# Splitting the first x tile on ScalarE by the queue that loads it, with a semaphore of its own for two of its sequences

A Trainium2 kernel in raw Bass, reviewed for correctness before it was run.

## The reference

~~~python
import numpy as np
import jax
import jax.numpy as jnp
def _softmax(x, axis=-1):
    return jax.nn.softmax(x, axis=axis)
def _gelu(x):
    return jax.nn.gelu(x, approximate=True)
def _silu(x):
    return jax.nn.silu(x)
def _sigmoid(x):
    return jax.nn.sigmoid(x)
def _layernorm(x, axis=-1, eps=1e-05):
    m = jnp.mean(x, axis=axis, keepdims=True)
    v = jnp.var(x, axis=axis, keepdims=True)
    return (x - m) / jnp.sqrt(v + eps)
def _scatter_add(tgt, idx, src, axis=0):
    return tgt.at[idx].add(src)
def _segment_sum(src, seg, n):
    return jax.ops.segment_sum(src, seg, n)
kernel_name = 'mk_cond_resid_d1_seqx_r8_a8d91d'
def setup_inputs(seed: int=0):
    np.random.seed(seed)
    _w = jnp.asarray
    def _rec_inputs():
        import jax
        import jax.numpy as jnp
        _rk = jax.random.key(seed)
        x = -0.000125 + 0.9999 * jax.random.normal(jax.random.fold_in(_rk, 1), (128, 32, 512), jnp.float32)
        _lenS = 32 - jax.random.randint(jax.random.fold_in(_rk, 7), (128,), 0, max(1, 32 // 4) + 1, jnp.int32)
        _lenS2 = 32 - jax.random.randint(jax.random.fold_in(_rk, 8), (128,), 0, max(1, 32 // 4) + 1, jnp.int32)
        itok_B_3_7 = jax.random.randint(jax.random.fold_in(_rk, 11), (128,), 3, 8, jnp.int32)
        return (x, itok_B_3_7)
    x, itok_B_3_7 = _rec_inputs()
    def _L0_cond_setup():
        import jax, jax.numpy as jnp
        import numpy as np
        MAX_LORAS, OUT, IN = (8, 512, 512)
        B, S = (4, 256)
        key = jax.random.key(seed)
        k1, k2, k3 = jax.random.split(key, 3)
        x = jax.random.normal(k1, (B, S, IN), dtype=jnp.float32)
        weight = jax.random.normal(k2, (MAX_LORAS, OUT, IN), dtype=jnp.float32) * 0.02
        adapter_ids = jax.random.randint(k3, (B,), 0, MAX_LORAS, dtype=jnp.int32)
        return {'x': x, 'weight': weight, 'adapter_ids': adapter_ids}
    _L0_cond_all = _L0_cond_setup()
    _L0_cond_in = {k: v for k, v in _L0_cond_all.items() if k in ('weight',)}
    del _L0_cond_all
    return {'x': x, 'itok_B_3_7': itok_B_3_7, 'L0_cond_weight': _L0_cond_in['weight']}
def reference(x, itok_B_3_7, L0_cond_weight):
    import jax
    import jax.numpy as jnp
    def _L0_cond_ref(x, weight, adapter_ids):
        import jax, jax.numpy as jnp
        import numpy as np
        MAX_LORAS, OUT, IN = (8, 512, 512)
        B, S = (4, 256)
        w = weight[adapter_ids]
        return jnp.einsum('bsi,boi->bso', x, w)
    x = x + _L0_cond_ref(x, L0_cond_weight, itok_B_3_7)
    return x
_drawn_inputs = setup_inputs
def setup_inputs(seed=0):
    import zlib
    import numpy as np
    out = dict(_drawn_inputs(seed))
    spreads = {}
    factors = {}
    for name, (base, spread) in spreads.items():
        noise = np.random.default_rng([zlib.crc32(name.encode()), seed]).standard_normal(out[name].shape)
        drawn = base * np.exp(spread * noise) if base else spread * noise
        out[name] = jnp.asarray(drawn.astype(out[name].dtype))
    for name, factor in factors.items():
        out[name] = (out[name] * factor).astype(out[name].dtype)
    return out
~~~

## The kernel before

This version passed the check below.

~~~python
from contextlib import ExitStack
import numpy as np
import concourse.bass as bass
from concourse import mybir
from concourse.alu_op_type import AluOpType as ALU
B, S, D, ADAPTERS = 128, 32, 512, 8
P = 128
SEQS = P // S
MIN_TILES = B // SEQS
FIRST_TILES = 2
MAX_TILES = FIRST_TILES + (B + (ADAPTERS - 1) * (SEQS - 1)) // SEQS
SLOTS = SEQS * MAX_TILES
CHUNKS = D // P
W_PITCH = D + 64
X_BUFS = 10
XT_BUFS = 4
W_BUFS = 2
NEEDED_FROM = (0, 2, 7, 11, 15, 20, 24, 28)
OUT_BANKS = 4
OUT_BUFS = 8
LEAD = XT_BUFS
TAIL_FROM = 31
PAIR = 2
NEXT_SLOTS = 6 * SEQS
FIRST_ADAPTER = ADAPTERS - 1
FIRST_KEY = 2048
POOL_TILE = 3
WARM = 2 * P
WARM_UPS = (8, 1, 7, 3, 6)
FIRST_ORDER = (("hi", "hi", 0), ("hi", "lo", 0), ("hi", "hi", 1), ("hi", "lo", 1), ("hi", "hi", 2), ("lo", "hi", 0),
               ("lo", "hi", 1), ("lo", "hi", 2), ("hi", "lo", 2), ("hi", "hi", 3), ("lo", "hi", 3), ("hi", "lo", 3))
NO_ROW = B * S
TAIL_SLOTS = SLOTS - SEQS * TAIL_FROM
KEY = ADAPTERS
MAX_KEY = B * KEY + ADAPTERS - 1 + FIRST_KEY
IN_TABLE = "the table is written from slots that the program has counted itself, all below this bound"
def routed_adapter_kernel(nc, x_t, ids, w_t, out):
    f32, f32r, bf16, i32 = (mybir.dt.float32, mybir.dt.float32r, mybir.dt.bfloat16, mybir.dt.int32)
    COPY = mybir.ActivationFunctionType.Copy
    SP_ENGINE, ACT_ENGINE, POOL_ENGINE = mybir.EngineType.SP, mybir.EngineType.Activation, mybir.EngineType.Pool
    out_rows = out.rearrange("b s d -> (b s) d")
    ctx = ExitStack()
    with ctx:
        def sb(name, shape, dt):
            return ctx.enter_context(nc.sbuf_tensor(name, shape, dt))
        def ps(name, shape, dt):
            return ctx.enter_context(nc.psum_tensor(name, shape, dt))
        def sem(name):
            return ctx.enter_context(nc.semaphore(name))
        w_hi = sb("w_hi", [P, ADAPTERS, CHUNKS, D], f32r)
        w_lo = sb("w_lo", [P, ADAPTERS, CHUNKS, D], f32r)
        w_raw = [sb(f"w_raw{n}", [P, CHUNKS, D], f32) for n in range(W_BUFS)]
        x_raw = [sb(f"x_raw{n}", [P, SEQS, CHUNKS, S], f32) for n in range(X_BUFS)]
        xt_hi = [sb(f"xt_hi{n}", [P, CHUNKS, SEQS, S], f32r) for n in range(XT_BUFS)]
        xt_lo = [sb(f"xt_lo{n}", [P, CHUNKS, SEQS, S], f32r) for n in range(XT_BUFS)]
        out_tile = [sb(f"out_tile{n}", [P, D], f32) for n in range(OUT_BUFS)]
        row_of = sb("row_of", [P, MAX_TILES], i32)
        at_of = sb("at_of", [1, SLOTS], i32)
        spare = sb("spare", [1, TAIL_SLOTS], f32)
        seq_to = sb("seq_to", [1, TAIL_SLOTS], i32)
        rank_of_tile = sb("rank_of_tile", [1, MAX_TILES], i32)
        tile_count = sb("tile_count", [1, 1], i32)
        tail_count = sb("tail_count", [1, 1], i32)
        identity = sb("identity", [P, CHUNKS, P], f32)
        earlier = sb("earlier", [P, P], bf16)
        ones = nc.const_aps.tensor(1.0, [P, WARM], bf16)
        own_weight = sb("own_weight", [P, 2 * ADAPTERS], f32)
        adapter_no = sb("adapter_no", [P, 2 * ADAPTERS], f32)
        ids_row = sb("ids_row", [1, B], i32)
        from_end = sb("from_end", [1, B], f32)
        first_from_end = sb("first_from_end", [1, B], f32)
        first_at = sb("first_at", [1, FIRST_TILES * SEQS], i32)
        sum_base = sb("sum_base", [1, 2 * ADAPTERS], bf16)
        least_tiles = sb("least_tiles", [P, ADAPTERS], f32)
        place_no = sb("place_no", [P, SLOTS], f32)
        to_end = sb("to_end", [P, P], bf16)
        row_in_seq = sb("row_in_seq", [P, 1], i32)
        row_base = sb("row_base", [P, 1], f32)
        ids_bf = sb("ids_bf", [1, B], bf16)
        own = sb("own", [P, 2 * ADAPTERS], bf16)
        tiles_i = sb("tiles_i", [P, ADAPTERS], i32)
        sorted_key = sb("sorted_key", [1, ADAPTERS], i32)
        masked = sb("masked", [P, ADAPTERS], f32)
        own_key = sb("own_key", [P, 1], f32)
        own_rank = sb("own_rank", [P, 1], f32)
        own_rank_b = sb("own_rank_b", [P, 1], bf16)
        first_tile = sb("first_tile", [P, 1], f32)
        place = sb("place", [P, 1], f32)
        in_slot = sb("in_slot", [P, SLOTS], bf16)
        tiles_f = sb("tiles_f", [1, 1], f32)
        warm = sb("warm", [1, 1], f32)
        out_ps = [ps(f"out_ps{n}", [P, D], f32) for n in range(OUT_BANKS)]
        earlier_ps = ps("earlier_ps", [P, ADAPTERS + 1], f32)
        slot_ps = ps("slot_ps", [P, SLOTS], f32)
        rank_ps = ps("rank_ps", [1, MAX_TILES], f32)
        warm_ps = ps("warm_ps", [P, WARM], f32)
        count_ps = out_ps[OUT_BANKS - 1]
        sums, keys, counts = (count_ps[:, 0:2 * ADAPTERS], count_ps[:, 0:ADAPTERS], count_ps[:, ADAPTERS:2 * ADAPTERS])
        is_own = own[:, ADAPTERS:2 * ADAPTERS]
        ids_ps = earlier_ps[:, ADAPTERS:ADAPTERS + 1]
        ids_row_loaded = sem("ids_row_loaded")
        ids_cast = sem("ids_cast")
        ids_turned = sem("ids_turned")
        constants_ready = sem("constants_ready")
        identity_clean = sem("identity_clean")
        own_ready = sem("own_ready")
        first_found = sem("first_found")
        earlier_counted = sem("earlier_counted")
        counts_ready = sem("counts_ready")
        ranks_ready = sem("ranks_ready")
        slots_ready = sem("slots_ready")
        slots_summed = sem("slots_summed")
        seqs_ready = sem("seqs_ready")
        rows_ready = sem("rows_ready")
        tables_ready = sem("tables_ready")
        route_step = sem("route_step")
        x_loaded = [sem(f"x_loaded{n}") for n in range(X_BUFS)]
        pool_x_loaded = sem("pool_x_loaded")
        w0_loaded = [sem(f"w0_loaded{c}") for c in range(CHUNKS)]
        w1_loaded = [sem(f"w1_loaded{c}") for c in range(CHUNKS)]
        w_loaded = [sem(f"w_loaded{n}") for n in range(W_BUFS)]
        x0_half_ready = sem("x0_half_ready")
        x_hi_ready = sem("x_hi_ready")
        x_lo_ready = sem("x_lo_ready")
        w0_plus_one = sem("w0_plus_one")
        w_plus_one = sem("w_plus_one")
        w_hi_ready = sem("w_hi_ready")
        w_lo_ready = sem("w_lo_ready")
        product_ready = sem("product_ready")
        out_copied = sem("out_copied")
        stored = [sem(f"stored{n}") for n in range(OUT_BUFS)]
        tail_stored = sem("tail_stored")
        all_stored = sem("all_stored")
        CONSTANTS = {"from_end": 1, "adapter_no": 2, "own_weight": 4, "earlier": 7, "sum_base": 8, "to_end": 9, "place_no": 10,
                     "least_tiles": 12, "row_in_seq": 13, "identity": 14}
        def load_rank_0(eng, chunks):
            for c in chunks:
                eng.dma_start(w_raw[0][:, c, :], w_t[FIRST_ADAPTER, c, :, 0:D]).then_inc(w0_loaded[c], 16)
        def wait_w_loaded(eng, rank, c):
            if rank == 0:
                eng.wait_ge(w0_loaded[c], 16)
            elif rank == 1:
                eng.wait_ge(w1_loaded[c], 16)
            else:
                eng.wait_ge(w_loaded[rank % W_BUFS], 16 * (rank // W_BUFS))
        def weight_steps(t):
            if t == NEEDED_FROM[1] - 1:
                return [(1, c) for c in range(CHUNKS)]
            return [(j, c) for j in range(2, ADAPTERS) for c in range(CHUNKS) if t == NEEDED_FROM[j] - 2 + c // 2]
        def weight_loads(t):
            return [j for j in range(2, ADAPTERS) if t == NEEDED_FROM[j] - 5]
        def add_one(eng, j, chunks):
            diagonal = w_raw[j % W_BUFS][:, :, :].rearrange("p c (k o) -> p (c k) o", o=P)[
                :, chunks.start * (CHUNKS + 1):(chunks.stop - 1) * (CHUNKS + 1) + 1:CHUNKS + 1, :]
            return eng.tensor_tensor(diagonal, diagonal, identity[:, chunks, :], ALU.add)
        def values_of(engine, table, columns, highest):
            _, values = nc.values_load_multi_w_load_instructions(
                table[0:1, columns], engines=[engine], min_val=0, max_val=highest,
                skip_runtime_bounds_check_because=IN_TABLE)
            return values
        def load_x(eng, n, m, b, loaded=None):
            eng.dma_start(x_raw[n][:, m, :, :], x_t[bass.ds(b, 1), :, :, :].rearrange("b p c r -> (b p) c r")
                          ).then_inc(x_loaded[n] if loaded is None else loaded, 16)
        def store(eng, n, m, b):
            eng.dma_start(out[bass.ds(b, 1), :, :].rearrange("b s d -> (b s) d"),
                          out_tile[n][S * m:S * m + S, :]).then_inc(tail_stored, 16)
        def conditional(eng, t, tiles):
            return eng.If(tiles > t)
        block = ctx.enter_context(nc.Block())
        @block.sync
        def _(sp):
            sp.dma_start(ids_row[:, :], ids.rearrange("(o b) -> o b", o=1)).then_inc(ids_row_loaded, 16)
            load_rank_0(sp, (1, 3))
            def load_tile(t, values):
                n = t % X_BUFS
                if t >= X_BUFS:
                    sp.wait_ge(x_lo_ready, t - X_BUFS + 1)
                for m, b in enumerate(values):
                    load_x(sp, n, m, b)
            def load_pair(t):
                values = values_of(SP_ENGINE, at_of, slice(SEQS * t, SEQS * (t + PAIR)), B)
                for i in range(PAIR):
                    load_tile(t + i, values[SEQS * i:SEQS * i + SEQS])
            sp.wait_ge(first_found, 1)
            first = values_of(SP_ENGINE, first_at, slice(0, FIRST_TILES * SEQS), B)
            load_tile(0, first[0:2])
            load_tile(1, first[SEQS:2 * SEQS])
            sp.wait_ge(seqs_ready, 1)
            load_tile(2, values_of(SP_ENGINE, at_of, slice(2 * SEQS, 3 * SEQS), B))
            load_pair(4)
            sp.wait_ge(seqs_ready, 2)
            for t in range(NEXT_SLOTS // SEQS, MIN_TILES, PAIR):
                load_pair(t)
            sp.wait_ge(tables_ready, 2)
            tiles = sp.value_load(tile_count[0:1, 0:1], min_val=MIN_TILES, max_val=MAX_TILES)
            for t in range(MIN_TILES, MAX_TILES):
                with conditional(sp, t, tiles):
                    load_tile(t, values_of(SP_ENGINE, at_of, slice(SEQS * t, SEQS * t + SEQS), B))
            tail = values_of(SP_ENGINE, seq_to, slice(0, TAIL_SLOTS // 2), B + TAIL_SLOTS - 1)
            def store_tile(t):
                sp.wait_ge(out_copied, t + 1)
                for m in range(2):
                    store(sp, t % OUT_BUFS, m, tail[2 * (t - TAIL_FROM) + m])
            for t in range(TAIL_FROM, MIN_TILES):
                store_tile(t)
            for t in range(MIN_TILES, MAX_TILES):
                with conditional(sp, t, tiles):
                    store_tile(t)
            tail_tiles = sp.value_load(tail_count[0:1, 0:1], min_val=MIN_TILES - TAIL_FROM, max_val=MAX_TILES - TAIL_FROM)
            sp.wait_ge(tail_stored, tail_tiles * (16 * SEQS))
            sp.sem_inc(all_stored, 1)
        @block.gpsimd
        def _(pool):
            def iota(out_, pattern, base, per_partition):
                nc.gpsimd.iota(out_, pattern, base=base, channel_multiplier=per_partition,
                               allow_small_or_imprecise_dtypes=True).then_inc(constants_ready, 1)
            iota(from_end[:, :], [[-1, B]], B, 0)
            iota(adapter_no[:, :], [[0, 2], [1, ADAPTERS]], 0, 0)
            nc.gpsimd.memset(own_weight[:, 0:ADAPTERS], float(KEY)).then_inc(constants_ready, 1)
            nc.gpsimd.memset(own_weight[:, ADAPTERS:2 * ADAPTERS], 1.0).then_inc(constants_ready, 1)
            iota(sum_base[:, 0:ADAPTERS], [[1, ADAPTERS]], 0, 0)
            nc.gpsimd.memset(sum_base[:, ADAPTERS:2 * ADAPTERS], 1.5).then_inc(constants_ready, 1)
            nc.gpsimd.affine_select(out=earlier[:, :], in_=ones[:, 0:P], compare_op=ALU.is_ge, fill=0.0,
                                    base=-1, pattern=[[1, P]], channel_multiplier=-1).then_inc(constants_ready, 1)
            pool.wait_ge(constants_ready, CONSTANTS["earlier"])
            nc.gpsimd.memset(sum_base[:, FIRST_ADAPTER:FIRST_ADAPTER + 1], float(FIRST_KEY)).then_inc(constants_ready, 1)
            iota(to_end[:, :], [[0, P]], B, -1)
            iota(place_no[:, :], [[1, SLOTS]], 0, 0)
            nc.gpsimd.memset(least_tiles[:, :], 0.0).then_inc(constants_ready, 1)
            pool.wait_ge(constants_ready, CONSTANTS["least_tiles"] - 1)
            nc.gpsimd.memset(least_tiles[:, FIRST_ADAPTER:FIRST_ADAPTER + 1], float(FIRST_TILES)).then_inc(constants_ready, 1)
            nc.gpsimd.iota(row_in_seq[:, :], [[0, 1]], base=0, channel_multiplier=1).then_inc(constants_ready, 1)
            nc.gpsimd.memset(identity[:, :, :], 0.0).then_inc(identity_clean, 1)
            pool.wait_ge(identity_clean, 1)
            nc.gpsimd.affine_select(out=identity[:, :, :], in_=identity[:, :, :], compare_op=ALU.not_equal, fill=1.0,
                                    base=0, pattern=[[0, CHUNKS], [-1, P]], channel_multiplier=1).then_inc(constants_ready, 1)
            pool.wait_ge(constants_ready, CONSTANTS["identity"])
            for c in range(CHUNKS):
                wait_w_loaded(pool, 0, c)
                add_one(nc.gpsimd, 0, slice(c, c + 1)).then_inc(w0_plus_one, 1)
            pool.wait_ge(seqs_ready, 1)
            for m, b in enumerate(values_of(POOL_ENGINE, at_of, slice(POOL_TILE * SEQS, (POOL_TILE + 1) * SEQS), B)):
                load_x(pool, POOL_TILE, m, b, pool_x_loaded)
            pool.wait_ge(rows_ready, 1)
            for t in range(TAIL_FROM):
                n = t % OUT_BUFS
                pool.wait_ge(out_copied, t + 1)
                nc.gpsimd.indirect_dma_start(
                    out=out_rows, out_offset=bass.IndirectOffsetOnAxis(ap=row_of[:, t:t + 1], axis=0),
                    in_=out_tile[n][:, :], in_offset=None,
                    bounds_check=NO_ROW - 1, oob_is_err=False).then_inc(stored[n], 16)
            for n in range(OUT_BUFS):
                pool.wait_ge(stored[n], 16 * ((TAIL_FROM - 1 - n) // OUT_BUFS + 1))
        @block.scalar
        def _(act):
            nc.scalar.activation(warm[:, :], ones[0:1, 0:1], COPY)
            load_rank_0(act, (0, 2))
            act.wait_ge(first_found, 1)
            for m, b in enumerate(values_of(ACT_ENGINE, first_at, slice(2, SEQS), B)):
                load_x(act, 0, m + 2, b)
            def load_rank_1(a, c):
                act.dma_start(w_raw[1][:, c, :], w_t[bass.ds(a, 1), c, :, 0:D].rearrange("a p o -> (a p) o")
                              ).then_inc(w1_loaded[c], 16)
            def load_rank(j):
                n = j % W_BUFS
                k = act.value_load(sorted_key[0:1, j:j + 1], min_val=0, max_val=MAX_KEY)
                act.wait_ge(w_lo_ready, (j - W_BUFS) * CHUNKS + CHUNKS)
                act.dma_start(w_raw[n][:, :, :], w_t[bass.ds(k & (KEY - 1), 1), :, :, 0:D].rearrange("a c p o -> p (a c) o"),
                              cond=k >= KEY, max_dma_last_dim=4 * D).then_inc(w_loaded[n], 16)
            def x_hi_part(t, chunks):
                return nc.scalar.activation(xt_hi[t % XT_BUFS][:, chunks, :, :],
                                            x_raw[t % X_BUFS][:, :, chunks, :].rearrange("p m c r -> p c m r"), COPY)
            def split_x(t):
                if t == POOL_TILE:
                    act.wait_ge(pool_x_loaded, 16 * SEQS)
                else:
                    by_pool = t % X_BUFS == POOL_TILE
                    act.wait_ge(x_loaded[t % X_BUFS], 16 * SEQS * (t // X_BUFS + (not by_pool)))
                if t >= XT_BUFS:
                    act.wait_ge(product_ready, t - XT_BUFS + 1)
                if t == 0:
                    x_hi_part(t, slice(0, CHUNKS // 2)).then_inc(x0_half_ready, 1)
                    x_hi_part(t, slice(CHUNKS // 2, CHUNKS)).then_inc(x_hi_ready, 1)
                else:
                    x_hi_part(t, slice(0, CHUNKS)).then_inc(x_hi_ready, 1)
            def split_weight(j, c):
                if j == 0:
                    act.wait_ge(w0_plus_one, c + 1)
                else:
                    act.wait_ge(w_plus_one, c + 1 if j == 1 else CHUNKS + j - 1)
                nc.scalar.activation(w_hi[:, j, c, :], w_raw[j % W_BUFS][:, c, :], COPY).then_inc(w_hi_ready, 1)
            def copy_out(t):
                n = t % OUT_BUFS
                act.wait_ge(product_ready, t + 1)
                if t >= OUT_BUFS:
                    act.wait_ge(stored[n], 16 * (t // OUT_BUFS))
                nc.scalar.activation(out_tile[n][:, :], out_ps[t % OUT_BANKS][:, :], COPY).then_inc(out_copied, 1)
            def copy_out_and_store(t):
                copy_out(t)
                act.wait_ge(out_copied, t + 1)
                for m in range(2):
                    store(act, t % OUT_BUFS, m + 2, tail[2 * (t - TAIL_FROM) + m])
            split_weight(0, 0)
            split_weight(0, 1)
            split_x(0)
            split_weight(0, 2)
            split_weight(0, 3)
            split_x(1)
            act.wait_ge(ranks_ready, 1)
            second = act.value_load(sorted_key[0:1, 1:2], min_val=0, max_val=MAX_KEY) & (KEY - 1)
            load_rank_1(second, 0)
            split_x(2)
            load_rank_1(second, 1)
            load_rank_1(second, 2)
            split_x(3)
            load_rank_1(second, 3)
            for t in range(MIN_TILES - LEAD):
                copy_out(t)
                split_x(t + LEAD)
                for j, c in weight_steps(t):
                    split_weight(j, c)
                for j in weight_loads(t):
                    load_rank(j)
            act.wait_ge(tables_ready, 2)
            tiles = act.value_load(tile_count[0:1, 0:1], min_val=MIN_TILES, max_val=MAX_TILES)
            tail = values_of(ACT_ENGINE, seq_to, slice(TAIL_SLOTS // 2, TAIL_SLOTS), B + TAIL_SLOTS - 1)
            for t in range(MIN_TILES - LEAD, MAX_TILES):
                if t < TAIL_FROM:
                    copy_out(t)
                elif t < MIN_TILES:
                    copy_out_and_store(t)
                else:
                    with conditional(act, t, tiles):
                        copy_out_and_store(t)
                if t + LEAD < MAX_TILES:
                    with conditional(act, t + LEAD, tiles):
                        split_x(t + LEAD)
        @block.vector
        def _(dve):
            steps = [0]
            def link(ins):
                steps[0] += 1
                ins.then_inc(route_step, 1)
                dve.wait_ge(route_step, steps[0])
            first, rest = slice(FIRST_TILES * SEQS, NEXT_SLOTS), slice(NEXT_SLOTS, SLOTS)
            dve.wait_ge(constants_ready, CONSTANTS["from_end"])
            dve.wait_ge(ids_row_loaded, 16)
            nc.vector.scalar_tensor_tensor(out=first_from_end[:, :], in0=ids_row[:, :], scalar=float(FIRST_ADAPTER),
                                           in1=from_end[:, :], op0=ALU.is_equal, op1=ALU.mult).then_inc(route_step, 1)
            nc.vector.tensor_copy(ids_bf[:, :], ids_row[:, :]).then_inc(ids_cast, 1)
            steps[0] += 1
            dve.wait_ge(route_step, steps[0])
            nc.vector.max(first_at[:, :], first_from_end[:, :]).then_inc(first_found, 1)
            dve.wait_ge(constants_ready, CONSTANTS["own_weight"])
            dve.wait_ge(ids_turned, 1)
            nc.vector.scalar_tensor_tensor(out=own[:, :], in0=adapter_no[:, :], scalar=ids_ps, in1=own_weight[:, :],
                                           op0=ALU.is_equal, op1=ALU.mult).then_inc(own_ready, 1)
            dve.wait_ge(counts_ready, 1)
            nc.vector.tensor_tensor_reduce(out=masked[:, :], in0=keys, in1=is_own, scale=1.0,
                                           scalar=0.0, op0=ALU.mult, op1=ALU.add, accum_out=own_key[:, 0:1]
                                           ).then_inc(route_step, 1)
            dve.wait_ge(constants_ready, CONSTANTS["least_tiles"])
            nc.vector.scalar_tensor_tensor(out=tiles_i[:, :], in0=counts, scalar=1.0 / SEQS, in1=least_tiles[:, :],
                                           op0=ALU.mult, op1=ALU.max).then_inc(route_step, 1)
            steps[0] += 2
            dve.wait_ge(route_step, steps[0])
            nc.vector.scalar_tensor_tensor(out=masked[:, :], in0=keys, scalar=own_key[:, 0:1], in1=tiles_i[:, :],
                                           op0=ALU.is_gt, op1=ALU.mult, accum_out=first_tile[:, 0:1]
                                           ).then_inc(route_step, 1)
            steps[0] += 1
            dve.wait_ge(route_step, steps[0])
            dve.wait_ge(earlier_counted, 1)
            link(nc.vector.tensor_tensor_reduce(out=masked[:, :], in0=earlier_ps[:, 0:ADAPTERS], in1=is_own,
                                                scale=1.0 / SEQS, scalar=first_tile[:, 0:1], op0=ALU.mult, op1=ALU.add,
                                                accum_out=place[:, 0:1]))
            nc.vector.tensor_scalar(in_slot[:, :], place_no[:, :], 1.0 / SEQS, place[:, 0:1], ALU.mult, ALU.is_equal
                                    ).then_inc(slots_ready, 1)
            link(nc.vector.tensor_scalar(masked[:, :], keys, own_key[:, 0:1], None, ALU.is_gt))
            link(nc.vector.tensor_reduce(out=own_rank[:, :], in_=masked[:, :], axis=mybir.AxisListType.X, op=ALU.add))
            nc.vector.tensor_copy(own_rank_b[:, :], own_rank[:, :]).then_inc(slots_ready, 1)
            dve.wait_ge(slots_summed, 1)
            nc.vector.tensor_copy(at_of[0:1, first], slot_ps[0:1, first]).then_inc(seqs_ready, 1)
            def split_weight(j, c):
                dve.wait_ge(w_hi_ready, j * CHUNKS + c + 1)
                nc.vector.tensor_tensor(w_lo[:, j, c, :], w_raw[j % W_BUFS][:, c, :], w_hi[:, j, c, :].bitcast(f32),
                                        ALU.subtract).then_inc(w_lo_ready, 1)
            def split_x(t):
                dve.wait_ge(x_hi_ready, t + 1)
                nc.vector.tensor_tensor(xt_lo[t % XT_BUFS][:, :, :, :],
                                        x_raw[t % X_BUFS][:, :, :, :].rearrange("p m c r -> p c m r"),
                                        xt_hi[t % XT_BUFS][:, :, :, :].bitcast(f32), ALU.subtract).then_inc(x_lo_ready, 1)
            split_weight(0, 0)
            split_weight(0, 1)
            split_x(0)
            split_weight(0, 2)
            split_weight(0, 3)
            nc.vector.max(sorted_key[0:1, :], keys[0:1, :]).then_inc(ranks_ready, 1)
            nc.vector.tensor_copy(at_of[0:1, rest], slot_ps[0:1, rest]).then_inc(seqs_ready, 1)
            dve.wait_ge(slots_summed, 2)
            nc.vector.tensor_copy(rank_of_tile[0:1, :], rank_ps[:, :]).then_inc(tables_ready, 1)
            split_x(1)
            link(nc.vector.tensor_scalar(row_in_seq[:, :], row_in_seq[:, :], S - 1, None, ALU.bitwise_and))
            link(nc.vector.tensor_scalar(row_base[:, :], row_in_seq[:, :], float(NO_ROW), None, ALU.add))
            by_place = slot_ps[:, :].rearrange("p (t m) -> p m t", m=SEQS)
            for m in range(SEQS):
                rows = slice(S * m, S * m + S)
                last = nc.vector.tensor_scalar(row_of[rows, :], by_place[rows, m, :], -float(S),
                                               row_base[rows, 0:1], ALU.mult, ALU.add)
            last.then_inc(rows_ready, 1)
            split_x(2)
            tail = slice(SLOTS - TAIL_SLOTS, SLOTS)
            link(nc.vector.scalar_tensor_tensor(out=spare[0:1, :], in0=slot_ps[0:1, tail], scalar=0.0,
                                                in1=place_no[0:1, 0:TAIL_SLOTS], op0=ALU.is_equal, op1=ALU.mult))
            link(nc.vector.tensor_scalar(spare[0:1, :], spare[0:1, :], float(B), None, ALU.add))
            by_half = seq_to[0:1, :].rearrange("o (h t m) -> o t h m", h=2, m=SEQS // 2)
            link(nc.vector.tensor_tensor(by_half, spare[0:1, :].rearrange("o (t h m) -> o t h m", h=2, m=SEQS // 2),
                                         slot_ps[0:1, tail].rearrange("o (t h m) -> o t h m", h=2, m=SEQS // 2), ALU.subtract))
            link(nc.vector.tensor_reduce(out=tiles_f[0:1, :], in_=tiles_i[0:1, :], axis=mybir.AxisListType.X, op=ALU.add))
            link(nc.vector.tensor_scalar(tail_count[0:1, :], tiles_f[0:1, :], -float(TAIL_FROM), None, ALU.add))
            nc.vector.tensor_copy(tile_count[0:1, :], tiles_f[0:1, :]).then_inc(tables_ready, 1)
            split_x(3)
            for t in range(MIN_TILES - LEAD):
                split_x(t + LEAD)
                for j, c in weight_steps(t):
                    if j == 1 and c == 0:
                        for k in range(CHUNKS):
                            wait_w_loaded(dve, j, k)
                            add_one(nc.vector, j, slice(k, k + 1)).then_inc(w_plus_one, 1)
                    elif c == 0:
                        wait_w_loaded(dve, j, c)
                        add_one(nc.vector, j, slice(0, CHUNKS)).then_inc(w_plus_one, 1)
                    split_weight(j, c)
            dve.wait_ge(tables_ready, 2)
            tiles = dve.value_load(tile_count[0:1, 0:1], min_val=MIN_TILES, max_val=MAX_TILES)
            for t in range(MIN_TILES, MAX_TILES):
                with conditional(dve, t, tiles):
                    split_x(t)
        @block.tensor
        def _(pe):
            def keep_warm(count):
                for _ in range(count):
                    nc.tensor.matmul(warm_ps[:, :], ones[:, 0:P], ones[:, :], start=True, stop=True)
            keep_warm(WARM_UPS[0])
            pe.wait_ge(ids_cast, 1)
            nc.tensor.matmul(ids_ps, ids_bf[:, :], ones[0:1, 0:1], start=True, stop=True).then_inc(ids_turned, 1)
            pe.wait_ge(constants_ready, CONSTANTS["to_end"])
            nc.tensor.matmul(sums, ones[0:1, 0:P], sum_base[:, :], start=True, stop=False)
            keep_warm(WARM_UPS[1])
            pe.wait_ge(own_ready, 1)
            nc.tensor.matmul(sums, ones[:, 0:P], own[:, :], start=False, stop=True).then_inc(counts_ready, 1)
            nc.tensor.matmul(earlier_ps[:, 0:ADAPTERS], earlier[:, :], is_own, start=True, stop=True).then_inc(earlier_counted, 1)
            keep_warm(WARM_UPS[2])
            pe.wait_ge(slots_ready, 1)
            nc.tensor.matmul(slot_ps[:, :], to_end[:, :], in_slot[:, :], start=True, stop=True).then_inc(slots_summed, 1)
            keep_warm(WARM_UPS[3])
            pe.wait_ge(slots_ready, 2)
            nc.tensor.matmul(rank_ps[:, :], own_rank_b[:, :], in_slot[:, :].rearrange("b (t m) -> b m t", m=SEQS)[:, 0, :],
                             start=True, stop=True).then_inc(slots_summed, 1)
            keep_warm(WARM_UPS[4])
            def multiply(t, rank):
                n, k = t % OUT_BANKS, t % XT_BUFS
                lefts, rights = {"hi": xt_hi, "lo": xt_lo}, {"hi": w_hi, "lo": w_lo}
                def product(left, right, c, start, stop):
                    return nc.tensor.matmul(out_ps[n][:, :], lefts[left][k][:, c, :, :].rearrange("p m r -> p (m r)"),
                                            rights[right][:, bass.ds(rank, 1), c, :].rearrange("p a o -> p (a o)"),
                                            start=start, stop=stop)
                if t == 0:
                    for i, (left, right, c) in enumerate(FIRST_ORDER):
                        if right == "lo":
                            pe.wait_ge(w_lo_ready, c + 1)
                        elif left == "hi":
                            pe.wait_ge(w_hi_ready, c + 1)
                            if c == 0:
                                pe.wait_ge(x0_half_ready, 1)
                            elif c == CHUNKS // 2:
                                pe.wait_ge(x_hi_ready, 1)
                        elif c == 0:
                            pe.wait_ge(x_lo_ready, 1)
                        last = product(left, right, c, i == 0, i == len(FIRST_ORDER) - 1)
                    last.then_inc(product_ready, 1)
                    return
                if t >= OUT_BANKS:
                    pe.wait_ge(out_copied, t - OUT_BANKS + 1)
                elif t == OUT_BANKS - 1:
                    pe.wait_ge(ranks_ready, 1)
                pe.wait_ge(w_lo_ready, rank * CHUNKS + CHUNKS)
                pe.wait_ge(x_hi_ready, t + 1)
                for c in range(CHUNKS):
                    product("hi", "hi", c, c == 0, False)
                    product("hi", "lo", c, False, False)
                pe.wait_ge(x_lo_ready, t + 1)
                for c in range(CHUNKS):
                    last = product("lo", "hi", c, False, c == CHUNKS - 1)
                last.then_inc(product_ready, 1)
            def rank_of(t):
                return pe.value_load(rank_of_tile[0:1, t:t + 1], min_val=0, max_val=ADAPTERS - 1)
            multiply(0, 0)
            for t in range(1, FIRST_TILES):
                multiply(t, 0)
            pe.wait_ge(tables_ready, 1)
            for t in range(FIRST_TILES, MIN_TILES):
                multiply(t, rank_of(t))
            pe.wait_ge(tables_ready, 2)
            tiles = pe.value_load(tile_count[0:1, 0:1], min_val=MIN_TILES, max_val=MAX_TILES)
            for t in range(MIN_TILES, MAX_TILES):
                with conditional(pe, t, tiles):
                    multiply(t, rank_of(t))
def kernel(**inputs):
    import concourse.bacc as bacc
    from concourse.bass_utils import run_bass_kernel_spmd
    x = np.asarray(inputs["x"])
    weight = np.asarray(inputs["L0_cond_weight"])
    x_t = np.zeros((B + 1, P, CHUNKS, S), x.dtype)
    x_t[1:] = x.reshape(B, S, CHUNKS, P).transpose(0, 3, 2, 1)[::-1]
    w_t = np.zeros((ADAPTERS, CHUNKS, P, W_PITCH), weight.dtype)
    w_t[:, :, :, :D] = weight.reshape(ADAPTERS, D, CHUNKS, P).transpose(0, 2, 3, 1)
    arrays = {"in_x": x_t, "in_ids": np.ascontiguousarray(inputs["itok_B_3_7"]), "in_weight": w_t}
    nc = bacc.Bacc("TRN2", target_bir_lowering=False, num_devices=1)
    args = [nc.dram_tensor(name, a.shape, mybir.dt.from_np(a.dtype), kind="ExternalInput").ap()
            for name, a in arrays.items()]
    out = nc.dram_tensor("out", (B + TAIL_SLOTS, S, D), mybir.dt.float32, kind="ExternalOutput").ap()
    routed_adapter_kernel(nc, *args, out)
    result = run_bass_kernel_spmd(nc, [arrays], core_ids=[0])
    return np.asarray(result.results[0]["out"])[:B]
~~~

## The change

Tile 0 of x arrives through two queues: SP loads sequences 0 and 1, and the Activation queue loads sequences 2 and 3. The change gives the Activation queue's two loads their own semaphore, `x0_rest_loaded`, so that ScalarE can round those two sequences to `xt_hi` as soon as they land, without waiting for SP's half. The remaining two sequences are then rounded in two halves of chunks, which keep the early start for TensorE through `x0_half_ready`. The waits for later tiles in the same buffer are reduced by the two loads now counted elsewhere.

~~~diff
--- before.py
+++ after.py
@@ -115,8 +115,9 @@
         tables_ready = sem("tables_ready")
         route_step = sem("route_step")
         x_loaded = [sem(f"x_loaded{n}") for n in range(X_BUFS)]
         pool_x_loaded = sem("pool_x_loaded")
+        x0_rest_loaded = sem("x0_rest_loaded")
         w0_loaded = [sem(f"w0_loaded{c}") for c in range(CHUNKS)]
         w1_loaded = [sem(f"w1_loaded{c}") for c in range(CHUNKS)]
         w_loaded = [sem(f"w_loaded{n}") for n in range(W_BUFS)]
         x0_half_ready = sem("x0_half_ready")
@@ -256,9 +257,9 @@
             nc.scalar.activation(warm[:, :], ones[0:1, 0:1], COPY)
             load_rank_0(act, (0, 2))
             act.wait_ge(first_found, 1)
             for m, b in enumerate(values_of(ACT_ENGINE, first_at, slice(2, SEQS), B)):
-                load_x(act, 0, m + 2, b)
+                load_x(act, 0, m + 2, b, x0_rest_loaded)
             def load_rank_1(a, c):
                 act.dma_start(w_raw[1][:, c, :], w_t[bass.ds(a, 1), c, :, 0:D].rearrange("a p o -> (a p) o")
                               ).then_inc(w1_loaded[c], 16)
             def load_rank(j):
@@ -266,24 +267,27 @@
                 k = act.value_load(sorted_key[0:1, j:j + 1], min_val=0, max_val=MAX_KEY)
                 act.wait_ge(w_lo_ready, (j - W_BUFS) * CHUNKS + CHUNKS)
                 act.dma_start(w_raw[n][:, :, :], w_t[bass.ds(k & (KEY - 1), 1), :, :, 0:D].rearrange("a c p o -> p (a c) o"),
                               cond=k >= KEY, max_dma_last_dim=4 * D).then_inc(w_loaded[n], 16)
-            def x_hi_part(t, chunks):
-                return nc.scalar.activation(xt_hi[t % XT_BUFS][:, chunks, :, :],
-                                            x_raw[t % X_BUFS][:, :, chunks, :].rearrange("p m c r -> p c m r"), COPY)
+            def x_hi_part(t, chunks, seqs=slice(0, SEQS)):
+                return nc.scalar.activation(xt_hi[t % XT_BUFS][:, chunks, seqs, :],
+                                            x_raw[t % X_BUFS][:, seqs, chunks, :].rearrange("p m c r -> p c m r"), COPY)
+            def split_x0():
+                ours, others = slice(2, SEQS), slice(0, 2)
+                act.wait_ge(x0_rest_loaded, 32)
+                x_hi_part(0, slice(0, CHUNKS), ours)
+                act.wait_ge(x_loaded[0], 32)
+                x_hi_part(0, slice(0, CHUNKS // 2), others).then_inc(x0_half_ready, 1)
+                x_hi_part(0, slice(CHUNKS // 2, CHUNKS), others).then_inc(x_hi_ready, 1)
             def split_x(t):
                 if t == POOL_TILE:
                     act.wait_ge(pool_x_loaded, 16 * SEQS)
                 else:
-                    by_pool = t % X_BUFS == POOL_TILE
-                    act.wait_ge(x_loaded[t % X_BUFS], 16 * SEQS * (t // X_BUFS + (not by_pool)))
+                    elsewhere = {0: 2, POOL_TILE: SEQS}.get(t % X_BUFS, 0)
+                    act.wait_ge(x_loaded[t % X_BUFS], 16 * (SEQS * (t // X_BUFS + 1) - elsewhere))
                 if t >= XT_BUFS:
                     act.wait_ge(product_ready, t - XT_BUFS + 1)
-                if t == 0:
-                    x_hi_part(t, slice(0, CHUNKS // 2)).then_inc(x0_half_ready, 1)
-                    x_hi_part(t, slice(CHUNKS // 2, CHUNKS)).then_inc(x_hi_ready, 1)
-                else:
-                    x_hi_part(t, slice(0, CHUNKS)).then_inc(x_hi_ready, 1)
+                x_hi_part(t, slice(0, CHUNKS)).then_inc(x_hi_ready, 1)
             def split_weight(j, c):
                 if j == 0:
                     act.wait_ge(w0_plus_one, c + 1)
                 else:
@@ -301,9 +305,9 @@
                 for m in range(2):
                     store(act, t % OUT_BUFS, m + 2, tail[2 * (t - TAIL_FROM) + m])
             split_weight(0, 0)
             split_weight(0, 1)
-            split_x(0)
+            split_x0()
             split_weight(0, 2)
             split_weight(0, 3)
             split_x(1)
             act.wait_ge(ranks_ready, 1)
~~~

## The check

The check is the build for the chip, then a run in the instruction-level simulator with its race detector on. The run must end, and the outputs must be finite and agree with the reference within bounds. The ways it can end:

A. it passes
B. a data race: two accesses to the same memory (SBUF, PSUM or DRAM) that nothing orders, a PSUM bank conflict among them
C. a semaphore race: a wait that different increments can meet, or an increment or clear that is not ordered with a wait and can change what the wait sees
D. deadlock or hang: instructions wait on each other for ever, whether the build finds the cycle, the simulator stops, or the run times out
E. NaN or inf turns up in an output or on the way
F. wrong values: finite, but they differ from the reference by more than the check allows
G. a read of memory that was never written or still holds another tile's data, or an access out of bounds
H. the build refuses the kernel: no space, an operand or instruction that the hardware rules do not allow, or a check of the builder such as low-precision accumulation
I. the chip stops the program with an error

## The review, before the run

**Counts on `x_loaded[0]`.** Tile 0 now adds only SP's two loads, from `load_tile(0, first[0:2])`, which is 32. Tiles 10, 20 and 30 add 64 each, giving totals of 32, 96, 160 and 224.
- `split_x0` waits for 32. The general wait is `16 * (SEQS * (t // X_BUFS + 1) - elsewhere)` with `elsewhere` 2, which gives 16·6 = 96, 16·10 = 160 and 16·14 = 224. All are exact.
- MAX_TILES is 2 + 149 // 4 = 39, so there is no tile 40.
- For buffer 3, `elsewhere` is 4. Tiles 13, 23 and 33 wait for 64, 128 and 192, as before. Tile 3 still uses `pool_x_loaded`.
- The other buffers wait for 64·(t // 10 + 1), also as before.

**`x0_rest_loaded`.** The loop over `values_of(ACT_ENGINE, first_at, slice(2, SEQS), B)` issues two DMAs of 16 each. The only wait is for 32, the full total, so no partial completion can satisfy it. It has one producer queue and one waiter.

**Increments crossing a wait.** Tile 10's loads follow `sp.wait_ge(x_lo_ready, 1)`. That needs VectorE's `split_x(0)`, which needs `x_hi_ready` 1, which ScalarE raises only after both waits in `split_x0`. No later increment of `x_loaded[0]` can meet the wait for 32. The same chain orders tile 20 behind the wait for 96.

**`x_raw[0]`.** There is one new overlap: ScalarE may read sequences 2 and 3 while SP's DMAs still write 0 and 1. The layout is [P, SEQS, CHUNKS, S], so the read covers elements 256–511 of a partition and the writes cover 0–255. They are disjoint. VectorE reads the whole tile after `x_hi_ready`, by which time ScalarE has waited for all four loads. Reuse by tile 10 is behind `x_lo_ready`, hence behind every read.

**`xt_hi[0]`, the place that deserves the least trust.** The first activation, `x_hi_part(0, slice(0, CHUNKS), ours)`, carries no increment. TensorE and VectorE learn of it only through the increments on the next two activations.
- The Trainium skill's PSUM page says ScalarE's queue is strict FIFO. The version that passed already depended on this ordering: VectorE read the first half of chunks knowing only `x_hi_ready`, which sat on the second activation.
- Coverage is complete: all chunks × sequences 2–3, chunks 0–1 × sequences 0–1, and chunks 2–3 × sequences 0–1. No unwritten NaN is left.
- TensorE reads chunks 0 and 1 (elements 0–255) after `x0_half_ready`. The third activation may still be writing, but only within elements 256–447. `pe.wait_ge(x_hi_ready, 1)` at chunk 2 protects the rest.
- The three writes interleave: 64-element runs at pitch 128 with disjoint bytes. Only a checker comparing bounding ranges, and refusing same-engine write pairs, would object. That is remote.

**Deadlock.** ScalarE waits first for its own loads, which it issued earlier, then for SP's. SP's tile 0 loads need only `first_found`. No cycle appears. Later waits are met exactly by issued loads, including those under `conditional`.

**Shapes and build.** Output and input are both [128, 4, 2, 32], then [128, 2, 2, 32] twice, with the same number of dimensions as before. The default `seqs=slice(0, SEQS)` reproduces the old pattern for other tiles. One more semaphore brings the kernel's own total to about 57.

**Calls.** ScalarE calls `split_x0()` once, then `split_x(1)`, `(2)`, `(3)` and `t + LEAD` from 4. Tile 0 never reaches the general function, so dropping its branch there is safe. `x_hi_ready` still rises once per tile, so `x_hi_ready >= t + 1` keeps its meaning.

**Numerics and PSUM.** The same elements are rounded by the same activation. Matmul order, accumulation flags and bank use are untouched.

A 0.94, B 0.02, C 0.01, D 0.01, E 0.003, F 0.007, G 0.003, H 0.005, I 0.002

Forecast: A.

## The result

The version passed the check. It also gave the right result on a Trainium2 chip.

## An earlier try

An earlier version of this change failed with a data race:

~~~text
PsumBankConflict: PSUM bank conflict (core 0): DVE READ(out_ps3) and the earlier Activation READ(out_ps3) both use PSUM bank 3, partitions 0-31, and nothing orders them: the earlier instruction is Activation instruction #114 and engine DVE is only synchronized with Activation instructions through #112. Two engines may not access one 2048-byte PSUM bank within the same 32-partition quadrant at the same time, reads included and whether or not their bytes overlap (here partitions 0-127 on Activation and 0-127 on DVE): the bank is one single-ported RAM per partition and the hardware does not arbitrate. On trn2 the NEFF runs to completion and NRT reports TRAINIUM_NC_ERROR_TYPE_PSUM_COLLISION (NRT_EXEC_COMPLETED_WITH_ERR, code 1004), a colliding read can return corrupted data and a colliding Activation or DVE write is mostly dropped; measured for every pairing of a PE write, an Activation read or write and a DVE read or write in one block, clean across quadrants and across banks. Order the two with a semaphore wait, or put them on different banks. (neuron-cc's scheduler fences such pairs, in a pass concourse does not run; Tile serializes the accesses to each PSUM bank.)
[cut]
~~~

From that version to this one:

~~~diff
--- before.py
+++ after.py
@@ -21,7 +21,6 @@
 LEAD = XT_BUFS
 TAIL_FROM = 31
 PAIR = 2
-HALF_LAG = 2
 NEXT_SLOTS = 6 * SEQS
 FIRST_ADAPTER = ADAPTERS - 1
 FIRST_KEY = 2048
@@ -117,6 +116,7 @@
         route_step = sem("route_step")
         x_loaded = [sem(f"x_loaded{n}") for n in range(X_BUFS)]
         pool_x_loaded = sem("pool_x_loaded")
+        x0_rest_loaded = sem("x0_rest_loaded")
         w0_loaded = [sem(f"w0_loaded{c}") for c in range(CHUNKS)]
         w1_loaded = [sem(f"w1_loaded{c}") for c in range(CHUNKS)]
         w_loaded = [sem(f"w_loaded{n}") for n in range(W_BUFS)]
@@ -129,7 +129,6 @@
         w_lo_ready = sem("w_lo_ready")
         product_ready = sem("product_ready")
         out_copied = sem("out_copied")
-        tail_half_copied = sem("tail_half_copied")
         stored = [sem(f"stored{n}") for n in range(OUT_BUFS)]
         tail_stored = sem("tail_stored")
         all_stored = sem("all_stored")
@@ -199,11 +198,8 @@
                 with conditional(sp, t, tiles):
                     load_tile(t, values_of(SP_ENGINE, at_of, slice(SEQS * t, SEQS * t + SEQS), B))
             tail = values_of(SP_ENGINE, seq_to, slice(0, TAIL_SLOTS // 2), B + TAIL_SLOTS - 1)
-            tail_tiles = sp.value_load(tail_count[0:1, 0:1], min_val=MIN_TILES - TAIL_FROM, max_val=MAX_TILES - TAIL_FROM)
-            tail_landings = sp.snap(tail_tiles * (16 * SEQS))
             def store_tile(t):
                 sp.wait_ge(out_copied, t + 1)
-                sp.wait_ge(tail_half_copied, t - TAIL_FROM + 1)
                 for m in range(2):
                     store(sp, t % OUT_BUFS, m, tail[2 * (t - TAIL_FROM) + m])
             for t in range(TAIL_FROM, MIN_TILES):
@@ -211,7 +207,8 @@
             for t in range(MIN_TILES, MAX_TILES):
                 with conditional(sp, t, tiles):
                     store_tile(t)
-            sp.wait_ge(tail_stored, tail_landings)
+            tail_tiles = sp.value_load(tail_count[0:1, 0:1], min_val=MIN_TILES - TAIL_FROM, max_val=MAX_TILES - TAIL_FROM)
+            sp.wait_ge(tail_stored, tail_tiles * (16 * SEQS))
             sp.sem_inc(all_stored, 1)
         @block.gpsimd
         def _(pool):
@@ -261,7 +258,7 @@
             load_rank_0(act, (0, 2))
             act.wait_ge(first_found, 1)
             for m, b in enumerate(values_of(ACT_ENGINE, first_at, slice(2, SEQS), B)):
-                load_x(act, 0, m + 2, b)
+                load_x(act, 0, m + 2, b, x0_rest_loaded)
             def load_rank_1(a, c):
                 act.dma_start(w_raw[1][:, c, :], w_t[bass.ds(a, 1), c, :, 0:D].rearrange("a p o -> (a p) o")
                               ).then_inc(w1_loaded[c], 16)
@@ -271,22 +268,25 @@
                 act.wait_ge(w_lo_ready, (j - W_BUFS) * CHUNKS + CHUNKS)
                 act.dma_start(w_raw[n][:, :, :], w_t[bass.ds(k & (KEY - 1), 1), :, :, 0:D].rearrange("a c p o -> p (a c) o"),
                               cond=k >= KEY, max_dma_last_dim=4 * D).then_inc(w_loaded[n], 16)
-            def x_hi_part(t, chunks):
-                return nc.scalar.activation(xt_hi[t % XT_BUFS][:, chunks, :, :],
-                                            x_raw[t % X_BUFS][:, :, chunks, :].rearrange("p m c r -> p c m r"), COPY)
+            def x_hi_part(t, chunks, seqs=slice(0, SEQS)):
+                return nc.scalar.activation(xt_hi[t % XT_BUFS][:, chunks, seqs, :],
+                                            x_raw[t % X_BUFS][:, seqs, chunks, :].rearrange("p m c r -> p c m r"), COPY)
+            def split_x0():
+                ours, others = slice(2, SEQS), slice(0, 2)
+                act.wait_ge(x0_rest_loaded, 32)
+                x_hi_part(0, slice(0, CHUNKS), ours)
+                act.wait_ge(x_loaded[0], 32)
+                x_hi_part(0, slice(0, CHUNKS // 2), others).then_inc(x0_half_ready, 1)
+                x_hi_part(0, slice(CHUNKS // 2, CHUNKS), others).then_inc(x_hi_ready, 1)
             def split_x(t):
                 if t == POOL_TILE:
                     act.wait_ge(pool_x_loaded, 16 * SEQS)
                 else:
-                    by_pool = t % X_BUFS == POOL_TILE
-                    act.wait_ge(x_loaded[t % X_BUFS], 16 * SEQS * (t // X_BUFS + (not by_pool)))
+                    elsewhere = {0: 2, POOL_TILE: SEQS}.get(t % X_BUFS, 0)
+                    act.wait_ge(x_loaded[t % X_BUFS], 16 * (SEQS * (t // X_BUFS + 1) - elsewhere))
                 if t >= XT_BUFS:
                     act.wait_ge(product_ready, t - XT_BUFS + 1)
-                if t == 0:
-                    x_hi_part(t, slice(0, CHUNKS // 2)).then_inc(x0_half_ready, 1)
-                    x_hi_part(t, slice(CHUNKS // 2, CHUNKS)).then_inc(x_hi_ready, 1)
-                else:
-                    x_hi_part(t, slice(0, CHUNKS)).then_inc(x_hi_ready, 1)
+                x_hi_part(t, slice(0, CHUNKS)).then_inc(x_hi_ready, 1)
             def split_weight(j, c):
                 if j == 0:
                     act.wait_ge(w0_plus_one, c + 1)
@@ -298,17 +298,15 @@
                 act.wait_ge(product_ready, t + 1)
                 if t >= OUT_BUFS:
                     act.wait_ge(stored[n], 16 * (t // OUT_BUFS))
-                mine = slice(0, D if t < TAIL_FROM else D // 2)
-                nc.scalar.activation(out_tile[n][:, mine], out_ps[t % OUT_BANKS][:, mine], COPY).then_inc(out_copied, 1)
+                nc.scalar.activation(out_tile[n][:, :], out_ps[t % OUT_BANKS][:, :], COPY).then_inc(out_copied, 1)
             def copy_out_and_store(t):
                 copy_out(t)
                 act.wait_ge(out_copied, t + 1)
-                act.wait_ge(tail_half_copied, t - TAIL_FROM + 1)
                 for m in range(2):
                     store(act, t % OUT_BUFS, m + 2, tail[2 * (t - TAIL_FROM) + m])
             split_weight(0, 0)
             split_weight(0, 1)
-            split_x(0)
+            split_x0()
             split_weight(0, 2)
             split_weight(0, 3)
             split_x(1)
@@ -438,21 +436,9 @@
                     split_weight(j, c)
             dve.wait_ge(tables_ready, 2)
             tiles = dve.value_load(tile_count[0:1, 0:1], min_val=MIN_TILES, max_val=MAX_TILES)
-            def copy_half(t):
-                n = t % OUT_BUFS
-                dve.wait_ge(product_ready, t + 1)
-                dve.wait_ge(stored[n], 16 * (t // OUT_BUFS))
-                nc.vector.tensor_copy(out_tile[n][:, D // 2:D], out_ps[t % OUT_BANKS][:, D // 2:D]).then_inc(tail_half_copied, 1)
-            for t in range(TAIL_FROM, MAX_TILES + HALF_LAG):
-                if MIN_TILES <= t < MAX_TILES:
-                    with conditional(dve, t, tiles):
-                        split_x(t)
-                late = t - HALF_LAG
-                if TAIL_FROM <= late < MIN_TILES:
-                    copy_half(late)
-                elif MIN_TILES <= late:
-                    with conditional(dve, late, tiles):
-                        copy_half(late)
+            for t in range(MIN_TILES, MAX_TILES):
+                with conditional(dve, t, tiles):
+                    split_x(t)
         @block.tensor
         def _(pe):
             def keep_warm(count):
@@ -499,8 +485,6 @@
                     return
                 if t >= OUT_BANKS:
                     pe.wait_ge(out_copied, t - OUT_BANKS + 1)
-                    if t - OUT_BANKS >= TAIL_FROM:
-                        pe.wait_ge(tail_half_copied, t - OUT_BANKS - TAIL_FROM + 1)
                 elif t == OUT_BANKS - 1:
                     pe.wait_ge(ranks_ready, 1)
                 pe.wait_ge(w_lo_ready, rank * CHUNKS + CHUNKS)
~~~

## Which parts matter

Each of these was run through the same check:

- the change without its part at lines 277 to 285 (from `by_pool = t % X_BUFS == POOL_TILE`) of the kernel before: deadlocked ("DeadlockException: Deadlock detected! / simulate(): machine quiescent with 17 timeline(s) still parked — deadlock: /   core 0 I-1456: parked on SemWait { wait: SyncWait { sync_type: semaphore, id: 146, ant_name: Some("out_copied"), wait_mode: sem_ge_imm, wait_value: Some(8), wait_reg: None }, receive_overhead_ns: 8 }")

## Why

**Recounted waits on buffer 0.** This is the place the evidence decides.
- SP's `load_tile(0, first[0:2])` adds 32 to `x_loaded[0]`. Tiles 10, 20 and 30 add 64 each, so the totals are 32, 96, 160 and 224.
- The new wait, `16 * (SEQS * (t // X_BUFS + 1) - elsewhere)` with `elsewhere` 2, asks for 96, 160 and 224.
- For buffer 3, `elsewhere` 4 keeps the old waits of 64, 128 and 192.

**The run with the old body of `split_x`.** That version kept `16 * SEQS * (t // X_BUFS + (not by_pool))` and deadlocked. By count, the wait for tile 10 is then 128, while `x_loaded[0]` stops at 96.
- In ScalarE's loop, trip 6 runs `copy_out(6)` and then `split_x(10)`. ScalarE parks there, with `out_copied` at 7.
- `copy_out(7)` comes later in ScalarE's code, in trip 7.
- Pool's store loop waits at trip 7 for `out_copied` 8, the value in the printed message. TensorE would ask for 8 only in `multiply(11)`. It stops earlier, at the latest in `multiply(10)`, which needs `x_hi_ready` 11.
- SP cannot supply the missing increments. Before the loads of tile 20 it waits for `x_lo_ready` 11. That needs VectorE's split of tile 10, which needs ScalarE's.

So 32 increments moved to another semaphore and left in a later wait are enough to stop the kernel.

**A semaphore of its own for two sequences.** `act.wait_ge(x0_rest_loaded, 32)` asks for the full count of two DMAs, so it proves that sequences 2 and 3 have landed. On the shared semaphore, a wait for 32 could be met by a mix of increments from all four loads. The Trainium skill's page "DMA: Bandwidth & Descriptors" warns of this for DMAs in flight on one semaphore. That slip was not run.

**Reading part of `x_raw[0]` while the rest is loaded.** Sequences are the outer free dimension, so `ours` reads elements 256–511 of each partition while SP fills 0–255. VectorE reads the whole tile only after `x_hi_ready`, which ScalarE raises after both load waits. Tile 10 overwrites the buffer only after `x_lo_ready` 1.

**Three writes into `xt_hi[0]`.** The first activation has no increment. It stands before the two activations that carry `x0_half_ready` and `x_hi_ready`, on the same engine. TensorE's chunks 0 and 1 need the first two activations, and chunk 2 waits for `x_hi_ready`. Putting `ours` after the increments would let TensorE read unwritten columns (not run).

**The earlier try.** It failed elsewhere. `copy_half` on VectorE and `copy_out` on ScalarE read opposite column halves of one `out_ps` bank. Both waited for `product_ready` and `stored[n]`, and nothing ordered one read against the other. This version has no `copy_half`, so ScalarE alone copies the products out of `out_ps`. That try had neither `x0_rest_loaded` nor `split_x0`, so it says nothing about them.

**Not settled.** No run isolates the separate semaphore or the order of the three activations. No timing is shown, so the gain is unknown.

## On a chip

On the chip the loads of tile 0 may land in another order than in the simulator. The full-count waits in the code do not depend on that order, and the one chip result reported was right. That the unsignalled first activation has finished writing when a later one signals rests on program order in the code and on that chip result.

## The review in hindsight

The forecast was right, and the deciding step was the count of every trip: "The general wait is `16 * (SEQS * (t // X_BUFS + 1) - elsewhere)` with `elsewhere` 2, which gives 16·6 = 96, 16·10 = 160 and 16·14 = 224." The run that kept the old formula deadlocked, as a wait for 128 against 96 predicts, so this was one place where the change could fail.

The review gave least trust to `xt_hi[0]`. It closed that by program order, the earlier kernel's same reliance, and a list of the covered chunks and sequences. Its citation is slightly thinner than its use: a strict FIFO queue does not by itself state that one activation's writes have landed when the next one signals. The precedent of the kernel that passed carries that point better, and the result agrees.

## What to carry to other kernels

When some loads of a buffer move to another semaphore, recount every later wait on the old one, for each reuse of the buffer and not only the first. Here a shortfall of 32 would show first at tile 10, and the printed wait belongs to an engine further down the chain. When two engines share the evacuation of a PSUM tile that lies in one bank, splitting it by columns is not enough: both reads touch the same bank and partitions, and something must order them.
